# A change to a kernel

A Trainium2 kernel in raw Bass for eight cores. Each change is traced through the code before it is run; then its result is given, and at the end why.

## The inputs

From the reference program:

~~~python
kernel_name = 'mk_audio_tower_d1_tok_aud1d768_r4_ddd79c'
~~~

The reference program's inputs, by name, type and shape, before any split over the cores:

~~~text
x: float32 [8, 120000]
L0_tok_conv_w0: float32 [128, 1, 10]
L0_tok_ln_g0: float32 [128]
L0_tok_ln_b0: float32 [128]
L0_tok_conv_w1: float32 [128, 128, 3]
L0_tok_ln_g1: float32 [128]
L0_tok_ln_b1: float32 [128]
L0_tok_conv_w2: float32 [128, 128, 3]
L0_tok_ln_g2: float32 [128]
L0_tok_ln_b2: float32 [128]
L0_tok_conv_w3: float32 [128, 128, 3]
L0_tok_ln_g3: float32 [128]
L0_tok_ln_b3: float32 [128]
L0_tok_conv_w4: float32 [128, 128, 3]
L0_tok_ln_g4: float32 [128]
L0_tok_ln_b4: float32 [128]
L0_tok_conv_w5: float32 [128, 128, 2]
L0_tok_ln_g5: float32 [128]
L0_tok_ln_b5: float32 [128]
L0_tok_conv_w6: float32 [128, 128, 2]
L0_tok_ln_g6: float32 [128]
L0_tok_ln_b6: float32 [128]
L0_tok_fln_g: float32 [128]
L0_tok_fln_b: float32 [128]
L0_tok_proj_w: float32 [128, 192]
L0_tok_proj_b: float32 [192]
L0_attn_w_qkv: float32 [576, 192]
L0_attn_w_proj: float32 [192, 192]
L0_attn_b_proj: float32 [192]
L0_ffn_gate_weight: float32 [8, 192]
L0_ffn_gate_bias: float32 [8]
L0_ffn_w1: float32 [8, 128, 192]
L0_ffn_w2: float32 [8, 192, 128]
L0_ffn_w3: float32 [8, 128, 192]
L0_ffn_sw1: float32 [128, 192]
L0_ffn_sw2: float32 [192, 128]
L0_ffn_sw3: float32 [128, 192]
~~~

## The kernel

This version passes the check below. Parts that the changes do not touch are left out, as marked.

~~~python
import math
from contextlib import ExitStack
import numpy as np
import concourse.bass as bass
from concourse import mybir
f32 = mybir.dt.float32
f16 = mybir.dt.float16
bf16 = mybir.dt.bfloat16
i32 = mybir.dt.int32
ACT = mybir.ActivationFunctionType
ALU = mybir.AluOpType
AX = mybir.AxisListType
CH = 128
BATCH, POS_ALL = 8, 374
CORES = 8
POS = -(-POS_ALL // CORES)
POS_PAD = POS + 1
SAMPLES = 320
X_ALL = 120000
TAPS = [10, 3, 3, 3, 3, 2, 2]
STEP0 = 4096
LAYER_COLS = [STEP0 >> l for l in range(6)]
STEPS = BATCH * POS_PAD * 64 // STEP0
BN = 6
EPS_SUM = CH * 1e-5
ROOT_CH = math.sqrt(CH)
QUAD, HALF = 4, 2
COLS = 512
XROWS = HALF * TAPS[0] * QUAD
SROWS = 3 * TAPS[0] * QUAD
X_LEN = STEP0 * (STEPS + 2) + 8
FRONT_SIZES = {"mask": XROWS, "chunk_sum": 8, "w0": CH, "w0_rows": QUAD * CH, "take_high": 1}
FRONT_COLS = sum(FRONT_SIZES.values())
FRONT_ENDS = np.cumsum(list(FRONT_SIZES.values())).tolist()
FRONT = {name: slice(end - size, end) for (name, size), end in zip(FRONT_SIZES.items(), FRONT_ENDS)}
# ... lines 36 to 38 left out
G0, G1, G2, G3 = range(4)
FIRST = {G0: 1, G1: 1, G2: 1, G3: 2}
LAST = {G0: STEPS, G1: STEPS, G2: STEPS, G3: STEPS + 3}
UNITS = [("L0", 6), ("L0", 7), (G2, 0), (G2, 1), ("L0", 0), ("L0", 1), (G0, 0), ("L0", 2), (G0, 1), ("L0", 3),
         (G1, 0), ("L0", 4), (G1, 1), ("L0", 5), (G3, 0), (G3, 1)]
BEHIND = [1] * 4 + [0] * 12
UNIT = {kind: u for u, kind in enumerate(UNITS)}
BANK = [0, 1, 2, 0, 1, 2, 0, 1, 2, 0, 1, 2, 0, 1, 2, 1]
STAGE = [u % 4 for u in range(16)]
VECTOR_CASTS = [[], [UNIT[G2, 1]], [], [], [UNIT[G3, 0]]]
VECTOR_HIGH = [u for place in VECTOR_CASTS for u in place]
TILES = {G0: [(1, t) for t in range(8)], G1: [(1, t) for t in range(8, 16)],
         G2: [(2, t) for t in range(8)],
         G3: [(3, t) for t in range(4)] + [(4, 0), (4, 1), (5, 0)]}
YPAIR = {G0: 0, G1: 1, G3: 0, G2: 1}
SPLIT_STEPS = {STEPS + 1: [0, 1, 2, 3, 4], STEPS + 2: [5, 6]}
JOIN_STEP, JOIN_GROUPS, JOIN_AT = 2, (G0, G1), (2,)
FILL = {"layer 3 gelu": 8, "layer 4 norm": 6, "layer 4 gelu": 6, "layer 5 norm": 6, "layer 5 gelu": 6,
        "layer 6 norm": 10, "layer 6 gelu": 2, "last norm": 12, "experts norm": 8, "experts input": 4}
GRAM_OPS, GRAM_FROM = 7, 3
# ... lines 59 to 64 stand in the diff
    return 0 if kind == "L0" else FIRST[kind]
def last_step(kind):
    return STEPS - 1 if kind == "L0" else LAST[kind]
def active(kind, s):
    return first_step(kind) <= s <= last_step(kind)
def layer_active(layer, s):
    return layer not in TAIL_STEPS or TAIL_STEPS[layer][0] <= s <= TAIL_STEPS[layer][1]
def tiles_of(g, s):
    return [(n, layer, t) for n, (layer, t) in enumerate(TILES[g]) if active(g, s) and layer_active(layer, s)]
def half_tiles(g, s, b):
    return [n for n, _, _ in tiles_of(g, s) if n // 4 == b]
def unit_active(u, s):
    kind, b = UNITS[u]
    return active(kind, s) if kind == "L0" else bool(half_tiles(kind, s, b))
def half_order(s):
    return (1, 0) if s > STEPS else (0, 1)
# ... lines 81 to 84 left out
def step_count(g, s):
    return sum(x <= s for x, _ in halves(g))
def halo_made(layer, n):
    kind = HALO_UNIT[layer][0]
    return all(active(kind, s) and layer_active(layer, s) for s in (n - 1, n))
# ... lines 90 to 93 left out
def units_at(n):
    units = [u for u in range(16) if unit_active(u, n - BEHIND[u])]
    return units if n <= STEPS else sorted(units, key=lambda u: (UNITS[u] == (G3, 0), u))
ORDER = [(u, n - BEHIND[u]) for n in range(STEPS + 4) for u in units_at(n)]
def vector_high(u, s):
    return u in VECTOR_HIGH or s > STEPS or (UNITS[u], s) == ((G2, 0), STEPS)
def high_count(u, s):
    return sum(vector_high(*x) == vector_high(u, s) for x in ORDER[:in_order(u, s)])
POOL_UNITS = sum(len(units_at(n)) for n in range(STEPS + 1))
# ... lines 103 to 107 left out
def conv_tower(nc, d, keep):
    lasting, gain_s, WH, WL, H5, M, bias, ones, wt, loads, splits = keep
    ident, gains = lasting[:, 0:128], lasting[:, 128:144]
    ctx = ExitStack()
    with ctx:
        def sb(name, shape, dt=f32):
            return ctx.enter_context(nc.sbuf_tensor(name, shape, dt))
        def ps(name, shape):
            return ctx.enter_context(nc.psum_tensor(name, shape, f32))
        def sem(name):
            return ctx.enter_context(nc.semaphore(name))
        front = sb("front_constants", [128, FRONT_COLS])
        mask = front[0:XROWS, FRONT["mask"]]
        chunk_sum = front[0:XROWS, FRONT["chunk_sum"]]
        w0 = front[0:TAPS[0], FRONT["w0"]]
        w0_rows = front[0:SROWS, FRONT["w0_rows"]].rearrange("p (q c) -> p q c", q=QUAD)
        take_high = front[0:SROWS, FRONT["take_high"]]
        W = sb("conv_w", [128, 16, CH])
        Wsum = sb("conv_w_sum", [128, 16])
        w0sum = sb("w0_sum", [TAPS[0], 1])
        w0c = sb("w0_centred", [TAPS[0], CH])
        row_sum = sb("w0_rows_sum", [SROWS, QUAD])
        row_high = sb("w0_rows_high", [SROWS, QUAD, CH], f16)
        w0_low = sb("w0_rows_low", [SROWS // 3, QUAD, CH], f16)
# ... lines 132 to 138 stand in the diff
        raw = [sb(f"raw_{n}", list(hi.shape)) for n, (_, hi, _) in enumerate(splits)]
        S = sb("windows_stacked", [SROWS, HALF, COLS], f16)
        H = [sb(f"act{l}", [128, 2, LAYER_COLS[l] + 2], f16) for l in range(5)]
        H.append(H5)
        probe = sb("gelu_table_probe", [1, 2])
        p_mean = sb("proj_mean", [128, 1])
# ... lines 145 to 151 left out
        zeros = sb("zeros", [128, 2, 1], f16)
        A = [sb(f"gelu{k}", [128, COLS]) for k in range(4)]
        T = [sb(f"scaled{k}", [128, 8, CH]) for k in range(2)]
        stats = sb("stats", [128, 4, BN])
        roots = {k: [sb(f"rsqrt_{k}_{n}", [128, w]) for n in range(3)] for k, w in (("g", 8), ("x", 32))}
        Y = [ps(f"Y{k}", [128, 8, CH]) for k in range(2)]
        E = [ps(f"E{k}", [128, COLS]) for k in range(3)]
        GB = ps("gram_bank", [128, COLS])
        def root_tiles(k, bank, at, width):
# ... lines 161 to 167 stand in the diff
        lasting_in = sem("lasting_in")
        weights_ready = sem("weights_ready")
        gains_ready = sem("gains_ready")
        w0_centred = sem("w0_centred")
        w0_turned = sem("w0_turned")
        w0_expanded = sem("w0_expanded")
# ... lines 174 to 180 stand in the diff
        proj_t = sem("proj_turned_done")
        proj_k = sem("proj_turns_kept")
        qkv_made = sem("proj_qkv_made")
        bias_cleared = sem("bias_buffers_cleared")
        bias_rounded = sem("bias_high_done")
        raw_in = sem("raw_in")
        mean_ready = sem("conv_w_mean_ready")
        row_mean = sem("w0_rows_mean_ready")
        first_weights = sem("layer_1_weights_ready")
# ... lines 190 to 194 left out
        w_centred = sem("conv_w_centred")
        w_high = sem("conv_w_high_done")
        z_ready = sem("z_ready")
        q_ready = sem("q_ready")
# ... lines 199 to 201 left out
        xn_done = sem("xn_done")
        xhl_done = sem("xhl_done")
        s_in = [sem(f"s_in{j}") for j in range(HALF)]
# ... lines 205 to 208 left out
        scaled = {g: sem(f"scaled{g}") for g in range(4)}
# ... lines 210 to 217 left out
        def every_target(u):
            kind, k = UNITS[u]
            if kind == "L0":
                return [(0, 1 + COLS * k, 0, COLS)]
            if kind == G0:
                return [(1, 1 + COLS * k, 0, COLS)]
            if kind == G1:
                return [(1, 1 + 1024 + COLS * k, 0, COLS)]
            if kind == G2:
                return [(2, 1 + COLS * k, 0, COLS)]
            if k == 0:
                return [(3, 1, 0, COLS)]
# ... lines 230 to 234 left out
        def high_half(eng, u, n):
            s = n - BEHIND[u]
            eng.wait_ge(gelu_done, in_order(u, s))
            kind, part = UNITS[u]
            reader, at = {"L0": (G0 if part < 4 else G1, s), G0: (G2, s - 1), G1: (G2, s - 1),
                          G2: (G3, s), G3: (G3, s)}[kind]
            if at >= FIRST[reader]:
                half = {G2: 0, G3: 1}.get(kind)
                eng.wait_ge(y_ready[reader], step_count(reader, at) if half is None else half_count(reader, at, half))
            for layer, last in enumerate(HALO_UNIT):
                if (kind, part) == last and halo_made(layer, s):
                    eng.wait_ge(halo[layer], halo_count(layer, s))
            for layer, col, c, cols in unit_target(u, s):
                dst, src = act_cols(layer, 0, col, cols, s), A[STAGE[u]][:, c:c + cols]
                if vector_high(u, s):
                    ins = nc.vector.tensor_copy(dst, src)
                else:
                    ins = nc.scalar.activation(dst, src, ACT.Copy)
            ins.then_inc(high_done[vector_high(u, s)], 1)
        join_turns = GB[:, 0:2 * 128 + 2]
        join_q = GB[:, 2 * 128 + 2:2 * 128 + 2 + D]
        join_bias_q = Y[1][:].rearrange("p t c -> p (t c)")[0:BROWS, 0:D]
        join_bias_kv = Y[1][:].rearrange("p t c -> p (t c)")[0:BROWS, COLS:COLS + 2 * D]
# ... lines 258 to 260 left out
        def wait_low(eng, u, s):
            n = in_order(u, s)
            if n > POOL_UNITS:
                eng.wait_ge(tail_low, n - POOL_UNITS)
            else:
                eng.wait_ge(low_done, n)
        def keep_halo(eng, layer, n, reader, count):
            if not halo_made(layer, n):
                return
            eng.wait_ge(y_ready[reader], count)
            wait_low(eng, UNIT[HALO_UNIT[layer]], n - 1)
            last = LAYER_COLS[layer]
            (nc.vector if n > STEPS else nc.gpsimd).tensor_tensor(
                H[layer][:, :, 0:1], H[layer][:, :, last:last + 1], zeros[:], ALU.add).then_inc(halo[layer], 1)
        def low_half(eng, u, n):
            s = n - BEHIND[u]
            eng.wait_ge(high_done[vector_high(u, s)], high_count(u, s))
            ops, done = (nc.vector, tail_low) if n > STEPS else (nc.gpsimd, low_done)
            for layer, col, c, cols in unit_target(u, s):
# ... lines 280 to 295 stand in the diff
                        sp.wait_ge(xhigh, g + 2)
                    if part == 1:
# ... lines 298 to 309 stand in the diff
                        sp.wait_ge(e_ready, in_order(UNIT["L0", 7], n - 1))
                    stack_windows(1, n - 1)
                if not active("L0", n):
# ... lines 313 to 319 stand in the diff
            later += [(dst, src, later_in) for dst, src in loads[JOIN_LOADS:]]
            share = -(-len(later) // STEPS)
            for n in range(STEPS + 1):
# ... lines 323 to 347 stand in the diff
                    last = nc.tensor.matmul(GB[:, n * 8:n * 8 + 8], Q[:, n * 128:n * 128 + 128], chunk_sum,
                                            start=True, stop=True)
                last.then_inc(v_ready, 1)
            def gram_r(g):
                pe.wait_ge(rx_ready, g + 2)
                for n in range(4):
                    last = nc.tensor.transpose(GB[0:XROWS, n * 128:n * 128 + 128], RX[:, n * XROWS:(n + 1) * XROWS],
# ... lines 355 to 362 stand in the diff
                begins = first == 0 if begins is None else begins
                if g == G0 and s == FIRST[G0] and begins:
                    pe.wait_ge(first_weights, 1)
                if g == G2 and s == FIRST[G2] and begins:
                    pe.wait_ge(weights_ready, 1)
                if begins:
                    before, at = {G0: (G3, s - 1), G1: (G2, s - 1), G3: (G0, s), G2: (G1, s)}[g]
                    if step_count(before, at):
                        pe.wait_ge(scaled[before], step_count(before, at))
                if g == G0 and first == 0 and halo_count(0, s - 1):
                    pe.wait_ge(halo[0], halo_count(0, s - 1))
                every = tiles_of(g, s)
                mine = [x for x in every if first <= x[0] < first + count]
                for n, layer, t in mine:
                    at = s if g == G2 else s - 1
                    v = {1: UNIT["L0", t // 2], 2: UNIT[(G0, G1)[t // 4 % 2], t // 2 % 2],
# ... lines 379 to 381 left out
                    taps = TAPS[layer]
                    w = 3 * (layer - 1)
                    src = H[layer - 1]
                    k = 0
                    for tap in range(taps):
                        c = 256 * t + tap
                        for part, wt_part in ((0, WH), (0, WL), (1, WH)):
                            last = nc.tensor.matmul(Y[YPAIR[g]][:, n, :], src[:, part, c:c + 255:2], wt_part[:, w + tap, :],
                                                    start=(k == 0), stop=(k == 3 * taps - 1))
# ... lines 391 to 397 left out
            def turn(g, b, n):
# ... lines 399 to 402 left out
                pe.wait_ge(scaled[g], half_count(g, s, b))
# ... lines 404 to 408 left out
            def layer0(c, n):
                u = UNIT["L0", c]
                s = n - BEHIND[u]
                if not active("L0", s):
                    return
                wait_bank(u, n)
                if s == 0 and c < QUAD:
                    rows = slice(0, SROWS // 3)
                    pe.wait_ge(xhigh, 1)
                    nc.tensor.matmul(E[BANK[u]][:], W0P[rows, c, :], XHL[rows, 0, :], start=True, stop=False)
                    nc.tensor.matmul(E[BANK[u]][:], w0_low[:, c, :], XHL[rows, 0, :], start=False, stop=False)
                    pe.wait_ge(xhl_done, 1)
                    nc.tensor.matmul(E[BANK[u]][:], W0P[rows, c, :], XHL[rows, 1, :], start=False, stop=True).then_inc(e_ready, 1)
# ... lines 422 to 477 left out
            for n in range(STEPS + 1):
                step(n)
            def turn_projection():
                pe.wait_ge(proj_c, 2)
                pe.wait_ge(xhl_done, STEPS + 1)
                pe.wait_ge(scaled[G2], step_count(G2, STEPS))
# ... lines 484 to 490 left out
            def keep_busy(count):
                for _ in range(count):
                    nc.tensor.matmul(Y[0][:, 0:4, :].rearrange("p t c -> p (t c)"), WH[:, 0, :], WH[:, 0:COLS // CH, :].rearrange("p t c -> p (t c)"), start=True, stop=True)
            n = STEPS + 1
# ... lines 495 to 499 left out
            with_qkv(join_q, PT1, PT2, slice(0, D))
            conv(G3, n, 0, 4)
            with_qkv(join_bias_q, PB1, PB2, slice(0, D))
            turn(G3, 1, n)
            with_qkv(join_bias_kv, PB1, PB2, slice(D, 3 * D))
            with_qkv(join_kv, PT1, PT2, slice(D, 3 * D))
            turn(G3, 0, n)
            keep_busy(FILL["layer 3 gelu"])
            n = STEPS + 2
# ... lines 509 to 512 left out
            n = STEPS + 3
# ... lines 514 to 517 left out
        def rsqrt_ops(tiles, source, n, at=0):
            x, xy, a, y0, xs, y1 = (t[:, at:at + n] for t in tiles)
            v = nc.vector
            yield lambda: v.tensor_scalar(x, source, 0.0, EPS_SUM, ALU.max, ALU.add)
            yield lambda: v.tensor_scalar(y0.bitcast(i32), x.bitcast(i32), -0.5, MAGIC, ALU.mult, ALU.add)
            yield lambda: v.tensor_tensor(xy, x, y0, ALU.mult)
            yield lambda: (v.scalar_tensor_tensor(a, xy, NEWTON1[0], y0, ALU.mult, ALU.mult),
                           v.tensor_tensor(xs, x, y0, ALU.mult))[-1]
            yield lambda: (v.scalar_tensor_tensor(y0, a, NEWTON1[1], y0, ALU.add, ALU.mult),
                           v.scalar_tensor_tensor(xy, a, NEWTON1[1], xs, ALU.add, ALU.mult))[-1]
            yield lambda: v.scalar_tensor_tensor(a, xy, NEWTON2[0], y0, ALU.mult, ALU.mult)
            yield lambda: v.scalar_tensor_tensor(y1, a, NEWTON2[1], y0, ALU.add, ALU.mult)
        @block.vector
        def _(dve):
            done = [0]
            def chained(ins):
# ... lines 534 to 545 stand in the diff
                GB[:, 0:TAPS[0]].unsqueeze(1).unsqueeze(3).to_broadcast([128, HALF, TAPS[0], QUAD]),
# ... lines 547 to 555 stand in the diff
                for n, op in enumerate(rsqrt_ops(gram_root, GB[:, 0:32], 32)):
                    if n:
                        dve.wait_ge(gram_link, base + n)
                    yield op().then_inc(gram_link, 1)
                dve.wait_ge(gram_link, base + GRAM_OPS)
                r = gram_root[5].rearrange("p (a q) -> p a q", q=QUAD).unsqueeze(2)
                nc.vector.tensor_copy(RX[:].rearrange("p (a k q) -> p a k q", k=TAPS[0], q=QUAD),
                                      r.to_broadcast([128, 4 * HALF, TAPS[0], QUAD])).then_inc(rx_ready, 1)
            def gram_rsqrt(g):
                for _ in gram_rsqrt_ops(g):
                    pass
            def gram_scale(g):
                dve.wait_ge(r_ready, g + 2)
                if g == 0:
                    dve.wait_ge(e_ready, in_order(UNIT["L0", QUAD - 1], 0))
                for j in range(HALF):
# ... lines 572 to 578 stand in the diff
                nc.vector.tensor_tensor(XHL[:, 1, :], scaled_windows, XHL[:, 0, :], ALU.subtract).then_inc(xhl_done, 1)
            every_square = stats[:].rearrange("p a (t x) -> p (a t) x", x=3)[:, :, 2]
            norm_links = {g: [0] for g in range(4)}
            def statistics(g, s, places, links, count):
                y = Y[YPAIR[g]]
                for p in sorted({n // 2 for n in places}):
                    if 2 * p + 1 in places:
                        pair = y[:, 2 * p:2 * p + 2, :].rearrange("p t c -> p c t")
                    else:
                        pair = y[:, 2 * p, :].unsqueeze(2).to_broadcast([128, CH, 2])
# ... lines 589 to 592 left out
            def scale(g, s, b):
# ... lines 594 to 596 left out
                before, at = {G0: (G3, s - 1), G3: (G0, s), G1: (G2, s - 1), G2: (G1, s)}[g]
# ... lines 598 to 601 left out
                p = slice(places[0], places[-1] + 1)
                nc.vector.tensor_tensor(T[YPAIR[g]][:, p, :], Y[YPAIR[g]][:, p, :],
                                        group_root[g][5][:, p].unsqueeze(2).to_broadcast([128, len(places), CH]),
                                        ALU.mult).then_inc(scaled[g], 1)
# ... lines 606 to 608 left out
            def norm(g, s, and_gram=False, begun=False):
# ... lines 610 to 614 left out
                gram = gram_rsqrt_ops(s) if and_gram else iter(())
                for n, op in enumerate(rsqrt_ops(group_root[g], every_square, 8)):
                    norm_links[g][0] += 1
                    op().then_inc(link[g], 1)
                    if n >= GRAM_FROM:
                        next(gram, None)
# ... lines 621 to 623 left out
                for b in range(2):
                    scale(g, s, b)
                    next(gram, None)
                for _ in gram:
# ... lines 628 to 631 left out
                for op in rsqrt_ops(group_root[g], every_square[:, 4 * b:4 * b + 4], 4, 4 * b):
                    made[0] += 1
                    op().then_inc(links, 1)
                    yield
                    dve.wait_ge(links, made[0])
            def cast(place, n):
# ... lines 638 to 664 stand in the diff
                cast(2, n)
                if active("L0", n):
                    gram_q(n)
                if active(G3, n):
                    norm(G3, n, active("L0", n))
                elif active("L0", n):
                    gram_rsqrt(n)
                cast(3, n)
                if active("L0", n):
                    gram_scale(n)
                if active(G2, n) and n < STEPS:
                    first_statistics(G2, n)
                cast(4, n)
            def centre_projection():
                dve.wait_ge(join_in, 16 * JOIN_LOADS)
                for w, mean, centred in ((wt["proj"], p_mean, Pc), (wt["proj_b"], pb_mean, pbc)):
                    chained(nc.vector.reduce_sum(mean[:], w[:], AX.X))
                    yield
                    chained(nc.vector.tensor_scalar(mean[:], mean[:], -1.0 / D, None, ALU.mult))
                    yield
                    nc.vector.tensor_tensor(centred[:], w[:], mean[:].to_broadcast(list(w.shape)), ALU.add).then_inc(proj_c, 1)
                    yield
                out_bias, low = slice(3 * D, 5 * D), slice(32, BROWS)
                chained(nc.vector.tensor_copy(bias[:, out_bias], wt["out_bias"][:]))
                yield
                nc.vector.tensor_tensor(bias[low, out_bias], wt["out_bias"][low, :], bias[low, out_bias], ALU.subtract)
            join = centre_projection()
            for n in range(STEPS + 1):
                step(n)
            def finish(u, n, between=iter(())):
                if UNITS[u] == (G3, 0):
                    keep_halo(dve, 3, n, G3, half_count(G3, n, 1))
                if UNITS[u] == (G3, 1):
# ... lines 698 to 703 left out
            n = STEPS + 1
            for _ in join:
                pass
            other_links = [0]
            first = norm_half_ops(G2, n - 1, 0, link[G2], norm_links[G2])
            second = norm_half_ops(G2, n - 1, 1, tail_link, other_links)
            for _ in first:
                next(second)
            scale(G2, n - 1, 0)
            for _ in second:
# ... lines 714 to 716 left out
            for _ in range(EARLY_OPS):
# ... lines 718 to 720 left out
            for _ in early:
                pass
            scale(G3, n, 1)
            for _ in norm_half_ops(G3, n, 0, link[G3], norm_links[G3]):
# ... lines 725 to 728 left out
            low = slice(32, BROWS)
            dve.wait_ge(bias_rounded, 2)
            for cols, row in ((slice(D, 3 * D), join_bias_kv), (slice(0, D), join_bias_q)):
                nc.vector.tensor_tensor(bias[low, cols], row[low], bias[low, cols], ALU.subtract)
            norm(G3, n + 1)
            finish(UNIT[G3, 1], n + 1)
            norm(G3, n + 2)
# ... lines 736 to 747 stand in the diff
            act.wait_ge(act_zero, 2)
            def gelu(u, n):
                s = n - BEHIND[u]
                act.wait_ge(e_ready, in_order(u, s))
                prev = previous_user(STAGE, u, n)
                if prev:
                    wait_low(act, prev[0], prev[1])
                for layer, _, c, cols in unit_target(u, s):
                    ins = nc.scalar.activation(A[STAGE[u]][:, c:c + cols], E[BANK[u]][:, c:c + cols], ACT.Gelu,
                                               scale=gain_s[:, layer:layer + 1], bias=gains[:, 8 + layer:9 + layer])
# ... lines 758 to 763 stand in the diff
                    if v not in VECTOR_HIGH and unit_active(v, at - BEHIND[v]):
                        high_half(act, v, at)
            for n in range(STEPS + 1):
                step(n)
            high_half(act, 15, STEPS)
            def split(n):
                act.wait_ge(raw_in, 16 * sum(len(srcs) for srcs, _, _ in splits))
                for k in SPLIT_STEPS.get(n, []):
                    nc.scalar.activation(splits[k][1][:], raw[k][:], ACT.Copy).then_inc(split_high, 1)
            def keep_projection():
                act.wait_ge(proj_t, 1)
                act.wait_ge(bias_cleared, 3)
                for dst, src in ((PT1[:], join_turns[:, 0:128]), (PT2[:], join_turns[0:D2, 128:256]),
                                 (PB1[:, 0:BROWS:32], join_turns[:, 256:257].to_broadcast([128, 2])),
                                 (PB2[:, 0:BROWS:32], join_turns[0:D2, 257:258].to_broadcast([D2, 2]))):
                    nc.scalar.activation(dst, src, ACT.Copy).then_inc(proj_k, 1)
            for n in range(STEPS + 1, STEPS + 4):
                for u in units_at(n):
                    if UNITS[u] == (G3, 1):
                        if n == STEPS + 1:
# ... lines 784 to 788 left out
                if n == STEPS + 1:
                    act.wait_ge(qkv_made, 1)
                    nc.scalar.activation(M[:, 0:D], join_q, ACT.Copy)
                    act.wait_ge(qkv_made, 2)
                    nc.scalar.activation(bias[:, 0:D], join_bias_q, ACT.Copy).then_inc(bias_rounded, 1)
                    act.wait_ge(qkv_made, 3)
                    nc.scalar.activation(bias[:, D:3 * D], join_bias_kv, ACT.Copy).then_inc(bias_rounded, 1)
                    act.wait_ge(qkv_made, 4)
                    nc.scalar.activation(M[:, D:3 * D], join_kv, ACT.Copy)
        @block.gpsimd
        def _(pool):
# ... lines 800 to 802 left out
            nc.gpsimd.memset(H5[:, :, (STEPS + 2) * 128:], 0.0)
# ... lines 804 to 807 left out
            pool.wait_ge(row_mean, 1)
            nc.gpsimd.tensor_tensor(w0_rows, w0_rows, row_sum[:].unsqueeze(2).to_broadcast([SROWS, QUAD, CH]), ALU.add)\
# ... lines 810 to 812 left out
            third = slice(0, SROWS // 3)
            nc.gpsimd.tensor_tensor(w0_low[:], w0_rows[third], row_high[third], ALU.subtract)\
                .then_inc(row_link, 1)
            pool.wait_ge(row_link, 3)
            nc.gpsimd.tensor_tensor(row_high[:], row_high[:], take_high.unsqueeze(2).to_broadcast([SROWS, QUAD, CH]),
                                    ALU.mult).then_inc(row_link, 1)
# ... lines 819 to 832 stand in the diff
                        keep_halo(pool, 1, n, G2, step_count(G2, n - 1))
                    if kind == (G3, 0):
                        keep_halo(pool, 2, n, G3, step_count(G3, n))
                        keep_halo(pool, 3, n, G3, step_count(G3, n))
                    if kind == (G3, 1):
                        keep_halo(pool, 4, n, G3, step_count(G3, n))
                    low_half(pool, u, n)
            for n in range(STEPS + 1):
                step(n)
            for n in sorted(SPLIT_STEPS):
                for k in SPLIT_STEPS[n]:
                    _, hi, lo = splits[k]
                    p = lo.shape[0]
                    pool.wait_ge(split_high, k + 1)
                    nc.gpsimd.tensor_tensor(lo[:], raw[k][0:p], hi[0:p], ALU.subtract)
# ... lines 848 to 850 left out
GPOS = POS_PAD // GROUPS
# ... lines 852 to 854 left out
HEADS, HD = 12, 16
SLOT = 32
CHUNK = 128 // SLOT
CHUNKS = HEADS // CHUNK
VSLOT = 4 * HD
# ... lines 860 to 886 left out
def tokens_part(nc, keep, wt, out, S, link, out_left):
    lasting, gain_s, WH, WL, H5, M, bias, ones = keep
    ident, gains = lasting[:, 0:128], lasting[:, 128:144]
    ctx = ExitStack()
    with ctx:
        def sb(name, shape, dt=f32):
            return ctx.enter_context(nc.sbuf_tensor(name, shape, dt))
        B = [ctx.enter_context(nc.psum_tensor(f"bank{k}", [128, COLS], f32)) for k in range(8)]
# ... lines 895 to 907 left out
        VN = [sb(f"values_normed_halves{k}", [TOK, GROUPS, HEADS, VSLOT], f16) for k in range(2)]
        ident16 = sb("ident_f16", [128, 128], f16)
        Q = sb("queries", [GPOS, GROUPS, HEADS, SLOT])
# ... lines 911 to 948 left out
        def wait_high(eng, n):
            eng.wait_ge(S["ex"], n + 1)
            eng.wait_ge(S["p_high_a" if n in SCALAR_HIGH else "p_high"], sum((u in SCALAR_HIGH) == (n in SCALAR_HIGH) for u in range(n + 1)))
# ... lines 952 to 960 left out
        def wait_hidden_low(eng, n):
            if n in VECTOR_UL:
                eng.wait_ge(S["hid_low_v"], VECTOR_UL.index(n) + 1)
            else:
                eng.wait_ge(S["hid_low"], n + 1)
# ... lines 966 to 968 left out
        def _(pe):
# ... lines 970 to 972 left out
            def turn(src, bank, width, sem_):
# ... lines 974 to 1030 left out
            def query_scores(bank, chunks):
                rows = 64 * len(chunks)
# ... lines 1033 to 1054 left out
            def vv_scores(n):
                g, half, third = UNITS_VV[n]
                bank = VV_BANKS[n % len(VV_BANKS)]
                rows = slice(VSLOT * half, VSLOT * (half + 1))
# ... lines 1059 to 1170 left out
        def _(act):
            A = nc.scalar.activation
# ... lines 1173 to 1180 left out
            for bank, some in ((3, slice(0, 2)), (2, slice(2, 3))):
# ... lines 1182 to 1184 left out
                A(raw[:, some, :], o, ACT.Copy).then_inc(S["v_raw"], 1)
# ... lines 1186 to 1196 left out
            A(KT[0][:], B[0][:, 0:NTOK], ACT.Copy).then_inc(S["kt_s"], 1)
            act.wait_ge(S["vn_f"], 1)
            A(VN[0][:].rearrange("p g h d -> p (g h) d")[:, :, HD:2 * HD], vn[:], ACT.Copy).then_inc(S["vn_h"], 1)
            for c in range(1, CHUNKS):
                act.wait_ge(S["kt"], c + 1)
                A(KT[c][:], B[c][:, 0:NTOK], ACT.Copy).then_inc(S["kt_s"], 1)
# ... lines 1203 to 1206 left out
            for k, p in VT_SCALAR:
                act.wait_ge(S["vt"], 3 * k + p + 1)
                A(VT[k][:, 2 * p:2 * p + 2, :], turned_values(k, p), ACT.Copy).then_inc(S["vt_s"], 1)
            for n in range(len(UNITS_VV)):
# ... lines 1211 to 1218 left out
                for k, rows in enumerate((128, 64)):
                    if n == QX_AT[k]:
                        act.wait_ge(S["s0in"], k + 1)
                        A(S0[0:rows, k, :], S0[0:rows, k, :], ACT.Exp, scale=0.25).then_inc(S["ex0"], 1)
                if n == QW_AT:
                    for g in range(GROUPS):
                        act.wait_ge(S["p0t"], max(g + 1, 2))
                        A(P[0][:, g, :, 0:GPOS], query_weights_turned(g), ACT.Copy).then_inc(S["p0_high"], 1)
            A(tiny[:, 1:2], tiny[:, 0:1], ACT.Sigmoid)
            for g in range(GROUPS):
                act.wait_ge(S["ot"], 2 * (g + 1))
                A(XT1[:, g_cols(g)], B[MIXED_BANKS[g]][:, 0:TOK], ACT.Copy).then_inc(S["ot_s"], 1)
                A(XT2[:, g_cols(g)], B[MIXED_BANKS[g]][0:D2, TOK:2 * TOK], ACT.Copy).then_inc(S["ot_s"], 1)
            for n, some in enumerate((slice(0, 2), slice(2, 3))):
                cols, wide = slice(some.start * TOK, some.stop * TOK), slice(0, (some.stop - some.start) * TOK)
                act.wait_ge(S["yt"], 2 * some.stop)
                A(YH[:, cols], B[NORMED_BANKS[n][0]][:, wide], ACT.Copy).then_inc(S["yh"], 1)
                A(YS[0:D2, cols], B[NORMED_BANKS[n][1]][0:D2, wide], ACT.Copy).then_inc(S["yh"], 1)
            act.wait_ge(S["xn"], GROUPS)
            for n, some in enumerate((slice(0, 2), slice(2, 3))):
                A(h0[:, some, :], B[KEPT[n]][:, 0:(some.stop - some.start) * D].rearrange("p (g d) -> p g d", d=D), ACT.Copy).then_inc(S["h0"], 1)
# ... lines 1240 to 1247 left out
        def _(dve):
            v = nc.vector
            count = [0]
            def chained(ins):
                count[0] += 1
                ins.then_inc(link, 1)
                dve.wait_ge(link, count[0])
# ... lines 1255 to 1281 left out
            v.tensor_tensor(TA[:], B[0][:, 0:NTOK].rearrange("p (g c) -> p g c", g=GROUPS),
                            r[:, 0:GROUPS].unsqueeze(2).to_broadcast([TOK, GROUPS, CH]), ALU.mult).then_inc(S["t6"], 1)
# ... lines 1284 to 1308 left out
            v.tensor_tensor(vn[:], raw[:].rearrange("p g (h d) -> p (g h) d", h=HEADS),
                            r.unsqueeze(2).to_broadcast([TOK, GROUPS * HEADS, HD]), ALU.mult).then_inc(S["vn_f"], 1)
            dve.wait_ge(S["vn_f"], 1)
            first, second = (VN[k][:].rearrange("p g h d -> p (g h) d") for k in range(2))
            high, low = first[:, :, 0:HD], first[:, :, 2 * HD:3 * HD]
            chained(v.tensor_copy(high, vn[:]))
            v.tensor_tensor(low, vn[:], high, ALU.subtract).then_inc(S["vn"], 1)
# ... lines 1316 to 1330 left out
            def query_weights_low(g):
                dve.wait_ge(S["p0_high"], max(g + 1, 2))
                v.tensor_tensor(P[1][:, g, :, 0:GPOS], query_weights_turned(g), P[0][:, g, :, 0:GPOS], ALU.subtract).then_inc(S["p0_low"], 1)
            def query_softmax(k):
                rows = (128, 64)[k]
# ... lines 1336 to 1341 left out
            def mixed_over_sum(g):
# ... lines 1343 to 1345 left out
                v.tensor_tensor(O[:, g, :].rearrange("p (h d) -> p h d", h=HEADS), mixed[:, :, 0:HD],
                                RZ[:, g, :].unsqueeze(2).to_broadcast([TOK, HEADS, HD]), ALU.mult).then_inc(S["o"], 1)
# ... lines 1348 to 1359 left out
            def normed_low(n, some):
                cols, wide = slice(some.start * TOK, some.stop * TOK), slice(0, (some.stop - some.start) * TOK)
                dve.wait_ge(S["yh"], 2 * n + 1)
                v.tensor_tensor(YL[:, cols], B[NORMED_BANKS[n][0]][:, wide], YH[:, cols], ALU.subtract).then_inc(S["yl"], 1)
                dve.wait_ge(S["yh"], 2 * n + 2)
                v.tensor_tensor(YS[D2:128, cols], B[NORMED_BANKS[n][1]][0:D2, wide], YS[0:D2, cols], ALU.subtract).then_inc(S["yl"], 1)
# ... lines 1366 to 1370 left out
            for g in range(GROUPS):
                v.tensor_scalar(xn[:, g, :], pair(KEPT, g), halves[:, g, 1:2], r[:, g:g + 1], ALU.subtract, ALU.mult).then_inc(S["xn"], 1)
            normed_low(0, slice(0, 2))
            normed_low(1, slice(2, 3))
            def gated(n):
# ... lines 1376 to 1379 left out
                v.tensor_tensor(U[n % 2][:], sl[n % 2][:], B[2 + n % 2][:, 0:NTOK], ALU.mult).then_inc(S["gated"], 1)
                dve.wait_ge(S["gated"], n + 1)
                v.tensor_copy(UH[:, n, :], U[n % 2][:]).then_inc(S["hid_high"], 1)
                if n in VECTOR_UL:
                    dve.wait_ge(S["hid_high"], n + 1)
                    v.tensor_tensor(UL[:, n, :], U[n % 2][:], UH[:, n, :], ALU.subtract).then_inc(S["hid_low_v"], 1)
# ... lines 1386 to 1432 left out
        def _(pool):
            nc.gpsimd.memset(K[:], 0.0).then_inc(S["padded"], 1)
            nc.gpsimd.memset(V[:], 1.0).then_inc(S["padded"], 1)
            nc.gpsimd.memset(Q[:], 0.0).then_inc(S["padded"], 1)
            pool.wait_ge(S["tiny"], 1)
            for k in range(2):
                nc.gpsimd.tensor_tensor(VN[k][:].rearrange("p g h d -> p (g h) d")[:, :, 3 * HD:],
                                        wt["near_v"][:, k * GPOS:(k + 1) * GPOS].unsqueeze(1).to_broadcast([TOK, GROUPS * HEADS, GPOS]),
                                        no_bias[:].unsqueeze(1).to_broadcast([TOK, GROUPS * HEADS, GPOS]), ALU.add).then_inc(S["mask"], 1)
# ... lines 1442 to 1453 left out
            nc.gpsimd.tensor_tensor(halves_v[:, 1, :], flat, halves_v[:, 0, :], ALU.subtract).then_inc(S["v_split"], 1)
# ... lines 1455 to 1458 left out
            for n in range(NFE):
# ... lines 1460 to 1462 left out
                nc.gpsimd.tensor_tensor(UL[:, n, :], U[n % 2][:], UH[:, n, :], ALU.subtract).then_inc(S["hid_low"], 1)
        @block.sync
        def _(sp):
            for n, gs_ in enumerate((slice(0, 2), slice(2, 3))):
                sp.wait_ge(S["acc"], GROUPS * (NFE - 1) + gs_.stop)
                sp.dma_start(out[gs_].rearrange("g p d -> p g d"), h0[:, gs_, :]).then_inc(out_left, 16)
            sp.wait_ge(out_left, 32)
JOIN_LOADS = 5
WEIGHTS = {
# ... lines 1472 to 1476 left out
def audio_tower(nc, d, out):
    ctx = ExitStack()
    with ctx:
        def sb(name, shape, dt=f32):
            return ctx.enter_context(nc.sbuf_tensor(name, shape, dt))
        S = {n: ctx.enter_context(nc.semaphore("s_" + n)) for n in TOKEN_SIGNALS}
        link = ctx.enter_context(nc.semaphore("token_link"))
# ... lines 1484 to 1486 left out
        WH = sb("conv_w_high", [128, 16, CH], f16)
        WL = sb("conv_w_low", [128, 16, CH], f16)
        M = sb("proj_qkv", [128, 3 * D])
# ... lines 1490 to 1493 left out
        src = {
# ... lines 1495 to 1499 left out
        loads = [(wt[n][:], src[n]) for n in WEIGHTS]
# ... lines 1501 to 1511 left out
def layout(inputs):
# ... lines 1513 to 1516 left out
    x5 = []
# ... lines 1518 to 1527 left out
    rows = np.arange(XROWS)
    chunk = rows // 40 * 4 + rows % 4
    front = np.zeros((128, FRONT_COLS), np.float32)
# ... lines 1531 to 1533 left out
    w0_rows = np.zeros((3, TAPS[0], QUAD, QUAD, CH), np.float32)
# ... lines 1535 to 1576 left out
~~~

## The check

Each version is built for the chip and then run in the instruction-level simulator with its race detector on. The run must end, and the outputs must be finite and agree with the reference within bounds. A version can fail by a data race, a semaphore race, a deadlock, NaN or inf, wrong values, a read of memory that it has not written, or a refusal by the build. The simulator fills memory that was never written with NaN and refuses most reads of bytes that still belong to an earlier tile.

## Change 1, to the kernel above

~~~diff
--- before.py
+++ after.py
@@ -59,6 +59,8 @@
 GROUP_ROOT_AT = 480
 G1_LINKS = 2 + GRAM_OPS
 EARLY_OPS = 2
+REST_CENTRE_BEFORE, REST_HIGH_BEFORE, REST_LOW_BEFORE = ("L0", 0), ("L0", 2), (G0, 1)
+START_FILL = {"loads": 7, "expanded": 1, "masked": 2, "products": 3, "roots": 10, "scaled": 5}
 TAIL_STEPS = {3: (2, STEPS + 1), 4: (3, STEPS + 2), 5: (4, STEPS + 3)}
 HALO_UNIT = [("L0", 7), (G1, 1), (G2, 1), (G3, 0), (G3, 1)]
 def first_step(kind):
@@ -132,7 +134,8 @@
         w0x = sb("w0_expanded", [128, XROWS])
         gram = sb("gram", [XROWS, XROWS])
         W0P = sb("w0_stacked", [SROWS, QUAD, CH], f16)
-        X = sb("windows", [XROWS, COLS])
+        X = [sb(f"windows{k}", [XROWS, COLS]) for k in range(2)]
+        idle = sb("idle_work", [128, COLS], f16)
         Q = sb("window_products", [XROWS, COLS])
         RX = sb("window_scales", [128, 4 * XROWS])
         XHL = sb("windows_high_low", [XROWS, 2, COLS], f16)
@@ -161,7 +164,7 @@
             return [bank[:, at + n * width:at + (n + 1) * width] for n in range(3)] + [t[:] for t in roots[k]]
         spare = Y[0][:].rearrange("p t c -> p (t c)")
         group_root = {g: root_tiles("g", *((spare, 7 * CH) if g == G3 else (GB, GROUP_ROOT_AT)), 8) for g in range(4)}
-        gram_root = root_tiles("x", GB, 32, 32)
+        gram_root = root_tiles("x", GB, 32, 32)[:5] + [GB[:, 128:160]]
         consts_in = sem("consts_in")
         w1_in = sem("layer_1_w_in")
         w_in = sem("w_in")
@@ -174,7 +177,9 @@
         w0_stacked = sem("w0_stacked")
         act_zero = sem("act_zero")
         setup = sem("setup_link")
-        x_in = sem("x_in")
+        x_in = [sem(f"x_in{k}") for k in range(2)]
+        idle_ready = sem("idle_work_cleared")
+        rows_in = sem("w0_rows_in")
         later_in = sem("later_in")
         join_in = sem("join_weights_in")
         proj_c = sem("proj_centred_done")
@@ -280,16 +285,23 @@
                 ins = ops.tensor_tensor(act_cols(layer, 1, col, cols, s), A[STAGE[u]][:, c:c + cols],
                                         act_cols(layer, 0, col, cols, s), ALU.subtract)
             ins.then_inc(done, 1)
+        def load_windows_on(eng, g):
+            k = (g + 1) % 2
+            for j in range(HALF):
+                for k5 in range(2):
+                    p = j * 40 + k5 * 20
+                    start = (g + 1) * STEP0 + j * 2048 + k5
+                    src = d["x5"][:, start:start + 2048]
+                    eng.dma_start(X[k][p:p + 20, :], src.rearrange("k (q n) -> k q n", q=QUAD)).then_inc(x_in[k], 16)
+        def x_loaded(g):
+            return 64 * ((g + 1) // 2 + 1)
         @block.sync
         def _(sp):
-            sp.dma_start(front[:], d["front"]).then_inc(consts_in, 16)
+            small = slice(0, FRONT["w0"].stop)
+            rows = slice(FRONT["w0_rows"].start, FRONT_COLS)
+            sp.dma_start(front[:, small], d["front"][:, small]).then_inc(consts_in, 16)
             def load_windows(g):
-                for j in range(HALF):
-                    for k5 in range(2):
-                        p = j * 40 + k5 * 20
-                        start = (g + 1) * STEP0 + j * 2048 + k5
-                        src = d["x5"][:, start:start + 2048]
-                        sp.dma_start(X[p:p + 20, :], src.rearrange("k (q n) -> k q n", q=QUAD)).then_inc(x_in, 16)
+                load_windows_on(sp, g)
             def stack_windows(j, g):
                 for part, row in ((0, 0), (0, 80), (1, 40)):
                     if row == 0:
@@ -298,12 +310,11 @@
                         sp.wait_ge(xhl_done, g + 2)
                     sp.dma_start(S[row:row + 40, j, :], XHL[j * 40:j * 40 + 40, part, :]).then_inc(s_in[j], 16)
             sp.dma_start(lasting[:], d["lasting"]).then_inc(lasting_in, 16)
-            load_windows(-1)
+            sp.dma_start(front[:, rows], d["front"][:, rows]).then_inc(rows_in, 16)
             taps = TAPS[1]
             sp.dma_start(W[:, 0:taps, :], d["wconv"][:, 0:taps, :]).then_inc(w1_in, 16)
+            load_windows(0)
             sp.dma_start(W[:, taps:, :], d["wconv"][:, taps:, :]).then_inc(w_in, 16)
-            sp.wait_ge(xn_done, 1)
-            load_windows(0)
             def step(n):
                 if n <= STEPS:
                     if n >= 1:
@@ -313,7 +324,7 @@
                     return
                 sp.wait_ge(e_ready, in_order(UNIT["L0", 3], n))
                 stack_windows(0, n)
-                sp.wait_ge(xn_done, n + 2)
+                sp.wait_ge(xn_done, n + 1)
                 load_windows(n + 1)
             later = [(dst, src, join_in) for dst, src in loads[:JOIN_LOADS]]
             later += [(w[row:row + src.shape[0]], src, raw_in) for w, (srcs, _, _) in zip(raw, splits) for row, src in srcs]
@@ -323,25 +334,33 @@
                 step(n)
                 for dst, src, done in later[n * share:(n + 1) * share]:
                     sp.dma_start(dst, src).then_inc(done, 16)
-            sp.wait_ge(x_in, 64 * (STEPS + 2))
+            for g in (STEPS - 1, STEPS):
+                sp.wait_ge(x_in[(g + 1) % 2], x_loaded(g))
             for j in range(HALF):
                 sp.wait_ge(s_in[j], stacked(j, STEPS - 1))
             sp.wait_ge(later_in, 16 * (len(loads) - JOIN_LOADS))
         @block.tensor
         def _(pe):
+            def start_busy(name):
+                for _ in range(START_FILL[name]):
+                    nc.tensor.matmul(Y[0][:, 0:4, :].rearrange("p t c -> p (t c)"), idle[:, 0:128], idle[:], start=True, stop=True)
+            pe.wait_ge(idle_ready, 1)
+            start_busy("loads")
             pe.wait_ge(lasting_in, 16)
             pe.wait_ge(w0_centred, 1)
             nc.tensor.transpose(GB[:, 0:TAPS[0]], w0c[:], ident[0:TAPS[0], 0:TAPS[0]]).then_inc(w0_turned, 1)
+            start_busy("expanded")
             pe.wait_ge(w0_expanded, 1)
             nc.tensor.matmul(GB[0:XROWS, 0:XROWS], w0x[:], w0x[:], start=True, stop=True).then_inc(w0_turned, 1)
+            start_busy("masked")
             pe.wait_ge(w0_expanded, 2)
             def gram_z(g):
-                pe.wait_ge(x_in, 64 * (g + 2))
+                pe.wait_ge(x_in[(g + 1) % 2], x_loaded(g))
                 if g >= 0:
                     pe.wait_ge(xhl_done, g + 1)
                 if active(G1, g):
                     pe.wait_ge(link[G1], G1_LINKS * g)
-                nc.tensor.matmul(GB[0:XROWS, :], gram[:], X[:], start=True, stop=True).then_inc(z_ready, 1)
+                nc.tensor.matmul(GB[0:XROWS, :], gram[:], X[(g + 1) % 2][:], start=True, stop=True).then_inc(z_ready, 1)
             def gram_v(g):
                 pe.wait_ge(q_ready, g + 2)
                 for n in range(4):
@@ -355,8 +374,11 @@
                                                ident[:])
                 last.then_inc(r_ready, 1)
             gram_z(-1)
+            start_busy("products")
             gram_v(-1)
+            start_busy("roots")
             gram_r(-1)
+            start_busy("scaled")
             pe.wait_ge(w0_stacked, 1)
             pe.wait_ge(act_zero, 2)
             def conv(g, s, first=0, count=8, begins=None):
@@ -534,12 +556,11 @@
                 done[0] += 1
                 ins.then_inc(setup, 1)
                 dve.wait_ge(setup, done[0])
+            nc.vector.memset(idle[:], 0.0).then_inc(idle_ready, 1)
             dve.wait_ge(consts_in, 16)
             chained(nc.vector.reduce_sum(w0sum[:], w0, AX.X))
             chained(nc.vector.tensor_scalar(w0sum[:], w0sum[:], -1.0 / CH, None, ALU.mult))
             nc.vector.tensor_tensor(w0c[:], w0, w0sum[:].to_broadcast([TAPS[0], CH]), ALU.add).then_inc(w0_centred, 1)
-            chained(nc.vector.reduce_sum(row_sum[:], w0_rows, AX.X))
-            nc.vector.tensor_scalar(row_sum[:], row_sum[:], -1.0 / CH, None, ALU.mult).then_inc(row_mean, 1)
             dve.wait_ge(w0_turned, 1)
             nc.vector.tensor_copy(
                 w0x[:].rearrange("p (j k q) -> p j k q", j=HALF, q=QUAD),
@@ -547,9 +568,12 @@
             ).then_inc(w0_expanded, 1)
             dve.wait_ge(w0_turned, 2)
             nc.vector.tensor_tensor(gram[:], GB[0:XROWS, 0:XROWS], mask, ALU.mult).then_inc(w0_expanded, 1)
+            dve.wait_ge(rows_in, 16)
+            chained(nc.vector.reduce_sum(row_sum[:], w0_rows, AX.X))
+            nc.vector.tensor_scalar(row_sum[:], row_sum[:], -1.0 / CH, None, ALU.mult).then_inc(row_mean, 1)
             def gram_q(g):
                 dve.wait_ge(z_ready, g + 2)
-                nc.vector.tensor_tensor(Q[:], GB[0:XROWS, :], X[:], ALU.mult).then_inc(q_ready, 1)
+                nc.vector.tensor_tensor(Q[:], GB[0:XROWS, :], X[(g + 1) % 2][:], ALU.mult).then_inc(q_ready, 1)
             def gram_rsqrt_ops(g):
                 dve.wait_ge(v_ready, g + 2)
                 base = GRAM_OPS * (g + 1)
@@ -572,7 +596,7 @@
                     if g >= 0 and stacked(j, g - 1):
                         dve.wait_ge(s_in[j], stacked(j, g - 1))
                 scaled_windows = GB[0:XROWS, :]
-                nc.vector.tensor_tensor(scaled_windows, scaled_windows, X[:], ALU.mult).then_inc(xn_done, 1)
+                nc.vector.tensor_tensor(scaled_windows, scaled_windows, X[(g + 1) % 2][:], ALU.mult).then_inc(xn_done, 1)
                 dve.wait_ge(xn_done, g + 2)
                 nc.vector.tensor_copy(XHL[:, 0, :], scaled_windows).then_inc(xhigh, 1)
                 dve.wait_ge(xhigh, g + 2)
@@ -638,27 +662,31 @@
                 for u in VECTOR_CASTS[place]:
                     if unit_active(u, n - BEHIND[u]):
                         high_half(dve, u, n)
-            gram_q(-1)
+            def centre_mean(taps):
+                chained(nc.vector.reduce_sum(Wsum[:, taps], W[:, taps, :], AX.X))
+                return nc.vector.tensor_scalar(Wsum[:, taps], Wsum[:, taps], -1.0 / CH, None, ALU.mult)
+            def split_first(taps):
+                chained(nc.vector.tensor_tensor(W[:, taps, :], W[:, taps, :],
+                                                Wsum[:, taps].unsqueeze(2).to_broadcast([128, taps.stop - taps.start, CH]), ALU.add))
+                chained(nc.vector.tensor_copy(WH[:, taps, :], W[:, taps, :]))
+                nc.vector.tensor_tensor(WL[:, taps, :], W[:, taps, :], WH[:, taps, :], ALU.subtract).then_inc(first_weights, 1)
             first = slice(0, TAPS[1])
             rest = slice(TAPS[1], 16)
-            dve.wait_ge(w_in, 16)
-            chained(nc.vector.reduce_sum(Wsum[:, rest], W[:, rest, :], AX.X))
-            nc.vector.tensor_scalar(Wsum[:, rest], Wsum[:, rest], -1.0 / CH, None, ALU.mult).then_inc(mean_ready, 1)
+            gram_q(-1)
+            dve.wait_ge(w1_in, 16)
+            chained(centre_mean(first))
             gram_rsqrt(-1)
             gram_scale(-1)
-            dve.wait_ge(w1_in, 16)
-            chained(nc.vector.reduce_sum(Wsum[:, first], W[:, first, :], AX.X))
-            chained(nc.vector.tensor_scalar(Wsum[:, first], Wsum[:, first], -1.0 / CH, None, ALU.mult))
-            chained(nc.vector.tensor_tensor(W[:, first, :], W[:, first, :],
-                                            Wsum[:, first].unsqueeze(2).to_broadcast([128, TAPS[1], CH]), ALU.add))
-            chained(nc.vector.tensor_copy(WH[:, first, :], W[:, first, :]))
-            nc.vector.tensor_tensor(WL[:, first, :], W[:, first, :], WH[:, first, :], ALU.subtract).then_inc(first_weights, 1)
+            split_first(first)
             def step(n):
                 if active(G2, n - 1):
                     norm(G2, n - 1, begun=True)
                 cast(0, n)
                 if active(G0, n):
                     norm(G0, n)
+                if n == 1:
+                    dve.wait_ge(w_in, 16)
+                    centre_mean(rest).then_inc(mean_ready, 1)
                 cast(1, n)
                 if active(G1, n):
                     norm(G1, n)
@@ -736,12 +764,11 @@
             finish(UNIT[G3, 1], n + 2)
         @block.scalar
         def _(act):
+            load_windows_on(act, -1)
             act.wait_ge(probe_zero, 1)
             nc.scalar.activation(probe[:, 1:2], probe[:, 0:1], ACT.Gelu)
             act.wait_ge(row_link, 1)
             nc.scalar.activation(row_high[:], w0_rows, ACT.Copy).then_inc(row_link, 1)
-            act.wait_ge(w_centred, 1)
-            nc.scalar.activation(WH[:, TAPS[1]:, :], W[:, TAPS[1]:, :], ACT.Copy).then_inc(w_high, 1)
             act.wait_ge(lasting_in, 16)
             nc.scalar.activation(gain_s[:], gains[:, 0:8], ACT.Copy, scale=ROOT_CH).then_inc(gains_ready, 1)
             act.wait_ge(gains_ready, 1)
@@ -758,6 +785,9 @@
                 ins.then_inc(gelu_done, 1)
             def step(n):
                 for u in range(16):
+                    if n == 1 and UNITS[u] == REST_HIGH_BEFORE:
+                        act.wait_ge(w_centred, 1)
+                        nc.scalar.activation(WH[:, TAPS[1]:, :], W[:, TAPS[1]:, :], ACT.Copy).then_inc(w_high, 1)
                     if unit_active(u, n - BEHIND[u]):
                         gelu(u, n)
                     v, at = (u - 1, n) if u else (15, n - 1)
@@ -819,14 +849,20 @@
             pool.wait_ge(row_link, 4)
             nc.gpsimd.tensor_tensor(W0P[:], w0_rows, row_high[:], ALU.add).then_inc(w0_stacked, 1)
             rest = slice(TAPS[1], 16)
-            pool.wait_ge(mean_ready, 1)
-            nc.gpsimd.tensor_tensor(W[:, rest, :], W[:, rest, :], Wsum[:, rest].unsqueeze(2).to_broadcast([128, 16 - TAPS[1], CH]),
-                                    ALU.add).then_inc(w_centred, 1)
-            pool.wait_ge(w_high, 1)
-            nc.gpsimd.tensor_tensor(WL[:, rest, :], W[:, rest, :], WH[:, rest, :], ALU.subtract).then_inc(weights_ready, 1)
+            def centre_rest():
+                pool.wait_ge(mean_ready, 1)
+                nc.gpsimd.tensor_tensor(W[:, rest, :], W[:, rest, :], Wsum[:, rest].unsqueeze(2).to_broadcast([128, 16 - TAPS[1], CH]),
+                                        ALU.add).then_inc(w_centred, 1)
+            def rest_low():
+                pool.wait_ge(w_high, 1)
+                nc.gpsimd.tensor_tensor(WL[:, rest, :], W[:, rest, :], WH[:, rest, :], ALU.subtract).then_inc(weights_ready, 1)
             def step(n):
                 for u in units_at(n):
                     kind = UNITS[u]
+                    if n == 1 and kind == REST_CENTRE_BEFORE:
+                        centre_rest()
+                    if n == 1 and kind == REST_LOW_BEFORE:
+                        rest_low()
                     if kind == ("L0", 0):
                         keep_halo(pool, 0, n, G0, step_count(G0, n))
                     if kind == (G0, 0):
~~~

### Trace

1. Hunks in order.
 - Constants: three placement tuples for the rest weights, plus `START_FILL`.
 - `X` becomes two [80, 512] f32 buffers; `idle` is a new [128, 512] f16 tensor.
 - `gram_root[5]` moves from SBUF to `GB[:, 128:160]`.
 - Semaphores: `x_in` is split in two; `idle_ready` and `rows_in` are new.
 - `load_windows_on` and `x_loaded` are added. SP splits the `front` load in two, issues load 0 at once, and waits `xn_done` at n+1 instead of n+2. The final SP waits change.
 - PE: idle matmuls into `Y[0][:, 0:4]`; `gram_z` reads `X[(g+1)%2]`.
 - DVE: memset of `idle`; the row mean moves later; the rest mean moves to step 1; the first-layer work is split around `gram_rsqrt`.
 - ACT: issues load -1; the rest `WH` copy moves into step 1.
 - Pool: the two rest operations move into step 1.

2. Window indices. STEPS = 8·48·64/4096 = 6. Load g writes `X[(g+1)%2]`: -1 to X[0], 0 to X[1], 1 to X[0], and so on up to 6 to X[1]. Each load makes four DMAs of 16, so 64. `x_loaded` gives 64 for g=-1, 64 for g=0, 128 for g=1, 192 for g=3 and 256 for g=5 and g=6. X[0] receives -1, 1, 3, 5, which is 256; X[1] receives 0, 2, 4, 6, which is 256. The last SP waits match and cannot hang.

3. Can load n+1 overwrite windows still being read? It writes X[n%2], last used by g=n-1. The last reader there is the `scaled_windows` multiply of `gram_scale(n-1)`, which raises `xn_done` to n+1. SP waits exactly n+1. `gram_z(n-1)` and `gram_q(n-1)` come earlier along `z_ready`, `q_ready`, `v_ready`, `rx_ready`, `r_ready`. For n=0, load 1 writes X[0] after `xn_done` 1, the reading of g=-1. For n=5, load 6 writes X[1] after `xn_done` 6, from g=4. In practice `stack_windows(0, n)` has already waited `xhl_done` at n+2. Closed by `sp.wait_ge(xn_done, n + 1)`.

4. Could increments of two loads mix on one `x_in`? The Trainium skill's DMA page warns about two DMAs in flight sharing a semaphore with intermediate counts. Here the wait of 64 on `x_in[0]` takes all four of load -1 (ACT queue), and load 1 (SP queue) is issued only after `xn_done` 1, which follows PE's passed wait. X[1] carries load 0 alone until `xn_done` 2. Each wait is for the full total with nothing later in flight. No semaphore race.

5. DVE reads of X carry no `x_in` wait. `gram_q(g)` waits `z_ready` g+2, incremented by the matmul issued behind `pe.wait_ge(x_in[(g + 1) % 2], x_loaded(g))`. That orders the DMA before the read.

6. Split `front`. `small` covers mask, chunk_sum and w0, columns 0 to 216; `rows` covers 216 to 729, w0_rows and take_high. No column is missed. w0 and mask are read after `consts_in` 16; chunk_sum is read by PE after `q_ready`, later still. w0_rows is first read behind `dve.wait_ge(rows_in, 16)`. Pool reads w0_rows and take_high after `row_mean`; ACT reads w0_rows after `row_link` 1. All printed readers follow `rows_in`. Lines 810-812 are left out, but they stand behind Pool's `row_mean` wait.

7. `gram_root`. `root_tiles` returns three GB tiles (32:64, 64:96, 96:128) and three SBUF tiles; the sixth is replaced by GB 128:160, adjacent and free of overlap. The group roots sit from 480 and the gram_v source in 0:32. The last operation takes `a` from PSUM and `y0` from SBUF: one PSUM input, fp32 output, so the PSUM page's limits hold. The copy to RX has one PSUM input. Does PE write the bank meanwhile? `gram_v` has finished at `v_ready`, and `gram_r` waits `rx_ready` g+2, incremented by the reader of 128:160. The link wait at `base + GRAM_OPS` orders the write before that read. Closed.

8. Idle matmuls. `idle` is memset by DVE and `pe.wait_ge(idle_ready, 1)` precedes them. Operands are f16, 128 by 128 and 128 by 512; the output is 512 fp32 columns, exactly one bank of `Y[0]`. The G3 root in `spare` is at 896, the other bank. No printed engine access touches Y[0] before conv G0; PE writes land in issue order, and conv opens with `start=(k == 0)`, so zeros do not remain. Closed.

9. Setup order on DVE. `chained` counts its own increments, so moving calls keeps the totals. `centre_mean(first)` chains the reduce and returns the scalar op, which is chained too; `split_first` then uses Wsum first columns. DVE waits `rows_in` and `w1_in`, both from SP DMAs that stand behind no wait. `w0_stacked` is needed by PE only after `gram_r(-1)`. No cycle.

10. Step 1, the riskiest for deadlock. DVE at n=1: cast(0) is an empty list, norm(G0,1), then `w_in`, then `mean_ready`. Pool at n=1: low halves of L0 6 and L0 7 (s=0), then `centre_rest` waits `mean_ready`. ACT at n=1 goes through L0 6, L0 7, L0 0, L0 1, (G0,0), then waits `w_centred` before L0 2. Does norm(G0,1) need a Pool low half held behind `centre_rest`? G0's tiles t=0..7 read layer 0 at s-1=0, columns up to 256·7+2+254=2048, so units L0 0..3 of step 0: done. The ACT stages: u=4 reuses u=0's, u=5 u=1's, both already lowered; u=6 reuses one from step 0. The halo for layer 0 at n=0 is not made. So norm(G0,1) needs nothing held, and ACT's own gelu of (G0,0) already needs that norm. PE lines 422-477 are left out, so its order within the step is unseen; layer0 for L0 0 and 1 needs only windows and banks, which ACT frees.

11. `rest_low` at Pool stands before (G0,1) and waits `w_high`, issued by ACT before gelu of L0 2; Pool passes low_half of L0 2 only after that gelu. PE's first G2 conv (s=1) waits `weights_ready` and reads G0's outputs at s=1, including the (G0,1) low half where its later tiles need it. Nothing up to `rest_low` (L0 0, L0 1, (G0,0), L0 2) reads a G2 result: `keep_halo` for layer 1 at n=1 returns at once since G1 is inactive at 0. No cycle shows. All three placements exist in `units_at(1)`, so each runs once.

12. Data hazards of the rest weights. DVE reads W rest after `w_in`; Pool writes W after `mean_ready`; ACT reads W after `w_centred`; Pool reads WH after `w_high`; G3 (s=2) follows G2 on PE. The chained reduce precedes the scalar op, and `mean_ready` is on that op. First taps occupy other columns. Closed.

13. Removed waits. ACT and Pool no longer synchronise before step 0 through `w_centred`, `mean_ready` and `w_high`; the step-0 operations read A, E and H, each with its own waits, and gains behind `lasting_in`. Space grows by 2 KiB + 1 KiB a partition; the full total cannot be formed.

14. Weighing. No fault is found. The riskiest new access is load 1 into X[0] over the g=-1 windows, closed by `sp.wait_ge(xn_done, n + 1)`; next is the step-1 chain, closed by `mean_ready` depending only on G0's reading of step-0 halves. The remaining doubt is PE's unseen step order. The forecast is a pass.

Verdict before the run: it passes the check (chance of passing: 87 in 100).

### Result

The version passed the check.

## Why change 1 passed

A near version deadlocked:

~~~text
DeadlockException: Deadlock detected!
simulate(): machine quiescent with 28 timeline(s) still parked — deadlock:
  core 0 I-258: parked on SemWait { wait: SyncWait { sync_type: semaphore, id: 225, ant_name: Some("gelu_done"), wait_mode: sem_ge_imm, wait_value: Some(1), wait_reg: None }, receive_overhead_ns: 12 }
  core 0 I-2619: parked on SemWait { wait: SyncWait { sync_type: semaphore, id: 201, ant_name: Some("z_ready"), wait_mode: sem_ge_imm, wait_value: Some(2), wait_reg: None }, receive_overhead_ns: 7 }
[cut]
~~~

From that version to this one:

~~~diff
--- before.py
+++ after.py
@@ -60,4 +60,5 @@
 G1_LINKS = 2 + GRAM_OPS
 EARLY_OPS = 2
+REST_CENTRE_BEFORE, REST_HIGH_BEFORE, REST_LOW_BEFORE = ("L0", 0), ("L0", 2), (G0, 1)
 START_FILL = {"loads": 7, "expanded": 1, "masked": 2, "products": 3, "roots": 10, "scaled": 5}
 TAIL_STEPS = {3: (2, STEPS + 1), 4: (3, STEPS + 2), 5: (4, STEPS + 3)}
@@ -769,6 +770,4 @@
             act.wait_ge(row_link, 1)
             nc.scalar.activation(row_high[:], w0_rows, ACT.Copy).then_inc(row_link, 1)
-            act.wait_ge(w_centred, 1)
-            nc.scalar.activation(WH[:, TAPS[1]:, :], W[:, TAPS[1]:, :], ACT.Copy).then_inc(w_high, 1)
             act.wait_ge(lasting_in, 16)
             nc.scalar.activation(gain_s[:], gains[:, 0:8], ACT.Copy, scale=ROOT_CH).then_inc(gains_ready, 1)
@@ -787,4 +786,7 @@
             def step(n):
                 for u in range(16):
+                    if n == 1 and UNITS[u] == REST_HIGH_BEFORE:
+                        act.wait_ge(w_centred, 1)
+                        nc.scalar.activation(WH[:, TAPS[1]:, :], W[:, TAPS[1]:, :], ACT.Copy).then_inc(w_high, 1)
                     if unit_active(u, n - BEHIND[u]):
                         gelu(u, n)
@@ -848,12 +850,18 @@
             nc.gpsimd.tensor_tensor(W0P[:], w0_rows, row_high[:], ALU.add).then_inc(w0_stacked, 1)
             rest = slice(TAPS[1], 16)
-            pool.wait_ge(mean_ready, 1)
-            nc.gpsimd.tensor_tensor(W[:, rest, :], W[:, rest, :], Wsum[:, rest].unsqueeze(2).to_broadcast([128, 16 - TAPS[1], CH]),
-                                    ALU.add).then_inc(w_centred, 1)
-            pool.wait_ge(w_high, 1)
-            nc.gpsimd.tensor_tensor(WL[:, rest, :], W[:, rest, :], WH[:, rest, :], ALU.subtract).then_inc(weights_ready, 1)
+            def centre_rest():
+                pool.wait_ge(mean_ready, 1)
+                nc.gpsimd.tensor_tensor(W[:, rest, :], W[:, rest, :], Wsum[:, rest].unsqueeze(2).to_broadcast([128, 16 - TAPS[1], CH]),
+                                        ALU.add).then_inc(w_centred, 1)
+            def rest_low():
+                pool.wait_ge(w_high, 1)
+                nc.gpsimd.tensor_tensor(WL[:, rest, :], W[:, rest, :], WH[:, rest, :], ALU.subtract).then_inc(weights_ready, 1)
             def step(n):
                 for u in units_at(n):
                     kind = UNITS[u]
+                    if n == 1 and kind == REST_CENTRE_BEFORE:
+                        centre_rest()
+                    if n == 1 and kind == REST_LOW_BEFORE:
+                        rest_low()
                     if kind == ("L0", 0):
                         keep_halo(pool, 0, n, G0, step_count(G0, n))
~~~

The weak place is the moved rest-weight chain. The passing version signals `mean_ready` only inside `if n == 1:`, after `norm(G0, n)`. Every wait on that chain must therefore stand after the step-0 work that `norm(G0, n)` needs. Pool calls `centre_rest()` under `n == 1 and kind == REST_CENTRE_BEFORE`. ACT waits `w_centred` only before `("L0", 2)` of step 1, after its gelu of `(G0, 0)`.

The near version kept `pool.wait_ge(mean_ready, 1)` and `act.wait_ge(w_centred, 1)` in the setup. ACT could then run no gelu before `w_centred`, and Pool could not give it before `mean_ready`. DVE had to get through step 0 and `norm(G0, 1)` first. The message fits: `z_ready` at 2 is `gram_q(0)` on DVE, since `dve.wait_ge(z_ready, g + 2)` gives 2. `gelu_done` at 1 means that no gelu had finished. Its waiter is likely PE waiting for a bank, but `wait_bank` is left out and the cut list names no engine.

The deciding rule comes from the code: a wait must not precede work that its own increment needs. Moving only the producer closed a cycle; moving the waits opened it.

The trace in hindsight. The forecast was right. Steps 10 and 11 decided it: Pool's and ACT's waits fall after everything that `norm(G0, 1)` needs. Step 13 saw the setup waits leave but did not say that keeping them would deadlock.

Step 10 is false in "u=6 reuses one from step 0". Unit 6 has stage 2. Step 0 runs units 4, 5, 7, 9, 11 and 13, with stages 0, 1, 3, 1, 3 and 1, and the other units of stage 2, namely 2, 10 and 14, have not yet run. Stage 2 therefore has no earlier user, and the conclusion stands.

Step 10 rested on PE lines left out. The pass settles that their order closes no cycle in the simulator, and that the space suffices. The chip was not run.

To carry over. When a signal moves from the setup into a later step of one engine, follow every wait on it, and on the signals derived from it, and check that none still stands before work which the moved producer itself needs.
